# A change to a kernel

A Trainium2 kernel in raw Bass. Each change is traced through the code before it is run; then its result is given, and at the end why.

## The inputs

The reference program's inputs, by name, type and shape:

~~~text
x: float32 [8, 256, 128]
ctx_1024: float32 [8, 256, 128]
mask_Bx1xSxS2_ik1: int32 [8, 1, 256, 256]
L0_attn_w_qkv: float32 [384, 128]
L0_attn_w_out: float32 [128, 128]
L0_attn_fc_code: float32 [1, 16, 2, 8]
L0_xattn_igate_kernel: float32 [384, 4]
L0_xattn_igate_bias: float32 [4]
L0_xattn_fgate_kernel: float32 [384, 4]
L0_xattn_fgate_bias: float32 [4]
L0_xattn_rms_scale: float32 [32]
L0_ffn_W_fc: float32 [512, 128]
L0_ffn_ln_w: float32 [512]
L0_ffn_ln_b: float32 [512]
L0_ffn_W_proj: float32 [128, 512]
L1_attn_norm_w: float32 [128]
L1_attn_norm_b: float32 [128]
L1_attn_in_w: float32 [256, 128]
L1_attn_in_b: float32 [256]
L1_attn_conv_w: float32 [128, 1, 3]
L1_attn_conv_b: float32 [128]
L1_attn_dt_w: float32 [64, 128]
L1_attn_dt_b: float32 [64]
L1_attn_b_w: float32 [64, 128]
L1_attn_b_b: float32 [64]
L1_attn_c_w: float32 [64, 128]
L1_attn_c_b: float32 [64]
L1_attn_a_log: float32 [64]
L1_attn_d: float32 [128]
L1_attn_out_w: float32 [128, 192]
L1_attn_out_b: float32 [128]
L1_xattn_Wk: float32 [128, 128]
L1_xattn_bk: float32 [128]
L1_xattn_Wq: float32 [128, 128]
L1_xattn_bq: float32 [128]
L1_xattn_Wv: float32 [128, 128]
L1_xattn_bv: float32 [128]
L1_xattn_W1: float32 [128, 512]
L1_xattn_b1: float32 [512]
L1_xattn_W2: float32 [512, 128]
L1_xattn_b2: float32 [128]
L1_ffn_W_in: float32 [21840, 128]
L1_ffn_b_in: float32 [21840]
L1_ffn_W_out: float32 [128, 21840]
L2_attn_Wq: float32 [128, 128]
L2_attn_Wk: float32 [128, 128]
L2_attn_Wv: float32 [128, 128]
L2_attn_Wo: float32 [128, 128]
L2_xattn_Wv: float32 [8, 8]
L2_xattn_Wk: float32 [8, 8]
L2_xattn_Wq: float32 [8, 8]
L2_xattn_Wo: float32 [128, 128]
L2_xattn_bo: float32 [128]
L2_ffn_router_w: float32 [128, 8]
L2_ffn_router_b: float32 [8]
L2_ffn_sw1: float32 [128, 256]
L2_ffn_sb1: float32 [256]
L2_ffn_sw2: float32 [256, 128]
L2_ffn_sb2: float32 [128]
L2_ffn_rw1: float32 [8, 128, 256]
L2_ffn_rb1: float32 [8, 256]
L2_ffn_rw2: float32 [8, 256, 128]
L2_ffn_rb2: float32 [8, 128]
L3_attn_W_dq: float32 [32, 128]
L3_attn_W_uq: float32 [128, 32]
L3_attn_W_dkv: float32 [32, 128]
L3_attn_W_uk: float32 [128, 32]
L3_attn_W_uv: float32 [128, 32]
L3_attn_W_o: float32 [128, 128]
L3_xattn_Wq1: float32 [128, 128]
L3_xattn_Wk1: float32 [128, 128]
L3_xattn_Wv1: float32 [128, 128]
L3_xattn_Wq2: float32 [128, 128]
L3_xattn_Wk2: float32 [128, 128]
L3_xattn_Wv2: float32 [128, 128]
L3_xattn_fc1_w: float32 [128, 128]
L3_xattn_fc1_b: float32 [128]
L3_xattn_fc2_w: float32 [128, 128]
L3_xattn_fc2_b: float32 [128]
L3_xattn_ln1_g: float32 [128]
L3_xattn_ln1_b: float32 [128]
L3_xattn_ln2_g: float32 [128]
L3_xattn_ln2_b: float32 [128]
L3_xattn_ln3_g: float32 [128]
L3_xattn_ln3_b: float32 [128]
L3_ffn_w_ln1: float32 [128]
L3_ffn_Wq: float32 [128, 1024]
L3_ffn_Wkva: float32 [128, 48]
L3_ffn_Wkvb: float32 [16, 512]
L3_ffn_Wo: float32 [1024, 128]
L3_ffn_w_ln2: float32 [128]
L3_ffn_Wgate: float32 [128, 8]
L3_ffn_expert_bias: float32 [8]
L3_ffn_Wg: float32 [8, 128, 64]
L3_ffn_Wu: float32 [8, 128, 64]
L3_ffn_Wd: float32 [8, 64, 128]
L3_ffn_sWg: float32 [1, 128, 64]
L3_ffn_sWu: float32 [1, 128, 64]
L3_ffn_sWd: float32 [1, 64, 128]
~~~

## The kernel

This version passes the check below. Parts that the changes do not touch are left out, as marked.

~~~python
from contextlib import ExitStack
import numpy as np
import concourse.bass as bass
from concourse import mybir
F32 = mybir.dt.float32
BF16 = mybir.dt.bfloat16
I32 = mybir.dt.int32
U32 = mybir.dt.uint32
ALU = mybir.AluOpType
ACT = mybir.ActivationFunctionType
AX = mybir.AxisListType
P = 128
B = 8
T = 256
D = 128
# ... lines 16 to 19 left out
SEQS = TILES * P // T
HALVES = T // P
LN_EPS = 1e-5
class Chain:
    def __init__(self, eng, sem, turn=0, per_turn=0):
        self.eng, self.sem, self.base, self.per_turn, self.n = eng, sem, turn * per_turn, per_turn, 0
# ... lines 26 to 43 left out
        last = v.bn_aggr(g.next_moments[:, n, :], g.x_stats[:, n, :])
    return last
def aggregate_behind(v, g, part, each):
    last = aggregate(v, g, range((part - 1) * each, part * each))
# ... lines 48 to 50 left out
    for k, of in enumerate((slice(0, NT - last), slice(NT - last, NT))):
# ... lines 52 to 60 left out
        last = v.tensor_scalar(dst[:, j, :], tiles_of(g.x, t, j), g.moments[:, n, 0:1].rearrange("p n o -> p (n o)"),
                               g.rstd[:, n], ALU.subtract, ALU.mult)
# ... lines 63 to 65 left out
        last = v.bn_stats(g.x_stats[:, bass.ds(t * TILES + j, 1), :].rearrange("p n s -> p (n s)"), tiles_of(g.x, t, j))
# ... lines 67 to 71 left out
        sb = lambda n, s, d=F32: ctx.enter_context(nc.sbuf_tensor("a0_" + n, s, d))
        ps = lambda n, s, d=F32: ctx.enter_context(nc.psum_tensor("a0_" + n, s, d))
        sem = lambda n: g.semaphore(nc, ctx, "a0_" + n)
# ... lines 75 to 88 left out
        mixT = sb("mixT", [P, COLS])
# ... lines 90 to 94 left out
        steps, mixed, w_made, w_ready = sem("steps"), sem("mixed"), sem("w_made"), sem("w_ready")
        xn_ready, xT_made, xnT_ready = sem("xn_ready"), sem("xT_made"), sem("xnT_ready")
# ... lines 97 to 102 left out
        pool_steps, denominator_ready, mix_summed = (
            sem(n) for n in ("pool_steps", "denominator_ready", "mix_summed"))
# ... lines 105 to 282 left out
    NH, HD = 4, 32
    V1 = HD + 1
    WIDE = T + P
    ALL = NT * P
    UNITS = B
    ROWS = UNITS * NH
    PIECES = 3
# ... lines 290 to 292 left out
        sb = lambda n, s, d=F32: ctx.enter_context(nc.sbuf_tensor("x0_" + n, s, d))
        ps = lambda n, s, d=F32: ctx.enter_context(nc.psum_tensor("x0_" + n, s, d))
        sem = lambda n: g.semaphore(nc, ctx, "x0_" + n)
# ... lines 296 to 300 left out
        ones, zeros = sb("ones", [ROWS, T]), sb("zeros", [ROWS, T])
# ... lines 302 to 319 left out
        steps, v_ready = sem("steps"), sem("v_ready")
        xn_ready, xT_made, xnT_ready, gates_made = sem("xn_ready"), sem("xT_made"), sem("xnT_ready"), sem("gates_made")
# ... lines 322 to 605 left out
        sb = lambda n, s, d=F32: ctx.enter_context(nc.sbuf_tensor("f0_" + n, s, d))
        ps = lambda n, s, d=F32: ctx.enter_context(nc.psum_tensor("f0_" + n, s, d))
        sem = lambda n: g.semaphore(nc, ctx, "f0_" + n)
# ... lines 609 to 611 left out
        hidden = sb("hidden", [P, NT, HID])
        hn = sb("hn", [P, 2, TILES, HID])
        h_stats, h_moments, h_rstd = sb("h_stats", [P, NT, 6]), sb("h_moments", [P, NT, 2]), sb("h_rstd", [P, NT])
        hT = sb("hT", [P, 2, CHUNKS, COLS])
# ... lines 616 to 620 left out
        xn_ready, xT_made, xnT_ready, h_made, gelu_ready = (
            sem(n) for n in ("xn_ready", "xT_made", "xnT_ready", "h_made", "gelu_ready"))
# ... lines 623 to 626 left out
        steps = sem("steps")
# ... lines 628 to 782 left out
def layer1_state_space(nc, g, w):
# ... lines 784 to 786 left out
    with ExitStack() as ctx:
        sb = lambda n, s, d=F32: ctx.enter_context(nc.sbuf_tensor("a1_" + n, s, d))
        ps = lambda n, s, d=F32: ctx.enter_context(nc.psum_tensor("a1_" + n, s, d))
        sem = lambda n: g.semaphore(nc, ctx, "a1_" + n)
# ... lines 791 to 800 left out
        ps_t, ps_x, ps_z, ps_dtc, ps_b = (ps(n, [P, COLS]) for n in ("ps_t", "ps_x", "ps_z", "ps_dtc", "ps_b"))
        ps_o = ps("ps_o", [P, TILES, D])
        prep, pool_steps, rate_exp, act_steps = sem("prep"), sem("pool_steps"), sem("rate_exp"), sem("act_steps")
        power_ready, root_ready, factor_ready, w_ready = sem("power_ready"), sem("root_ready"), sem("factor_ready"), sem("w_ready")
        x_ready, summed, stats_taken = sem("x_ready"), sem("summed"), sem("stats_taken")
        xn_ready, xT_made, xnT_ready, xz_made, proj_ready, zT_ready, gates_made = (
            sem(n) for n in ("xn_ready", "xT_made", "xnT_ready", "xz_made", "proj_ready", "zT_ready", "gates_made"))
# ... lines 808 to 859 left out
            step(v.tensor_copy(bias_rows[0:1, :], w["out_b"]))
            step(v.tensor_tensor(b_rest[:, 0, :], w["out_b"], bias_rows[0:1, :], ALU.subtract))
# ... lines 862 to 990 left out
def attention16(nc, g, w, name, tag, scale, from_x, causal, values_from_x=False, tail=None):
    NH, HD = 16, 8
    PIECES = 3
    PRODUCTS = ((0, 0), (1, 0), (2, 0), (0, 1), (1, 1), (0, 2))
    STEP = 8
    STACK = STEP * HD
    MAX_ROW = len(PRODUCTS)
    V1 = 32
    WIDE = T + P if causal else 2 * T
    PAIRS = NH // 2
    UNITS = B
    ALL = UNITS * PAIRS
    SIDE = 4
# ... lines 1004 to 1019 stand in the diff
        minus_max = sb("minus_max", [P, 2, HALVES, NH])
        max_rest, max_pieces = sb("max_rest", [NH, 2, T]), sb("max_pieces", [NH, 2, PIECES, T], BF16)
        probs, sumsT = sb("probs", [P, HELD, 2, WIDE]), sb("sumsT", [P, 2, T])
        inverse, mixed = sb("inverse", [P, HALVES, SIDE]), sb("mixed", [P, 2, HALVES, NH, HD])
        mixT = sb("mixT", [P, UNITS, T]) if tail else None
        hT = sb("hT", [P, 2, 4, COLS]) if tail == "mlp" else None
        if causal:
            eyes, masks = sb("eyes", [P, 2, P], BF16), sb("masks", [P, 2, 4, P], BF16)
        else:
            ident16 = sb("ident16", [P, P], BF16)
            mask_int = sb("mask_int", [P, 2, 2, HALVES, T], I32)
            masks = sb("masks", [P, RINGS, 2, HALVES, T], BF16)
        ps_s, ps_z = ps("ps_s", [P, 2, 2, 512]), ps("ps_z", [P, 2, 512])
        ps_o, ps_p = ps("ps_o", [P, 512]), ps("ps_p", [P, 512])
        const_ready, cleared, max_keys_ready, ones_ready = (
            sem(n) for n in ("const_ready", "cleared", "max_keys_ready", "ones_ready"))
        constant_rows = [sem(f"constant_rows{ring}") for ring in range(RINGS)]
        xn_ready, xT_made, q_made, k_made, v_made, split = (
# ... lines 1038 to 1044 stand in the diff
            sem(n) for n in ("back_made", "inverted", "mixT_made", "y_made", "divided", "added", "stats_taken"))
# ... lines 1046 to 1055 stand in the diff
        mix_in, y_in = (lambda r, late=n: unit_at(r - late) for n in (14, 15))
        slots = range(FIRST, LAST)
        side_taken = {"maxima": maxima_taken, "mix": mix_taken, "y": y_taken, "tokens": tokens_taken, "q": q_taken, "k": k_taken, "v": v_taken}
        side_uses, sum_uses = [], []
        for slot in slots:
# ... lines 1061 to 1069 left out
        by_parts = lambda a: a.rearrange("p (j k) -> p j k", j=3)[:, 0::2, :]
        @block.sync
        def _(sp):
            def set_constant_rows(ring):
                sp.dma_start(keys[MAX_ROW::STEP, ring, :, :], max_keys[:, :]).then_inc(constant_rows[ring], 16)
                for dst in (queries, keys):
                    sp.dma_start(dst[MAX_ROW + 1::STEP, ring, :, :], zeros[:, :]).then_inc(constant_rows[ring], 16)
            def load_masks(u):
                if u >= 2:
                    sp.wait_ge(mask_ready, u - 1)
# ... lines 1080 to 1096 stand in the diff
                    sp.dma_start(queries[MAX_ROW + STEP * k::STACK, u % RINGS, :, :], max_pieces[:, u % 2, k, :])\
                      .then_inc(rows_stored[u % 2], 16)
            g.load_next(sp)
            sp.wait_ge(max_keys_ready, 2)
            set_constant_rows(0)
# ... lines 1102 to 1112 stand in the diff
        @block.gpsimd
        def _(pool):
            pool.memset(zeros[:, :], 0.0)
            pool.memset(max_keys[:, :], 0.0).then_inc(cleared, 1)
            pool.wait_ge(cleared, 1)
            pool.memset(max_keys[0:PIECES * PAIRS, :], 1.0).then_inc(max_keys_ready, 1)
            pool.memset(max_keys[STACK:STACK + PIECES * PAIRS, :], 1.0).then_inc(max_keys_ready, 1)
# ... lines 1120 to 1130 stand in the diff
                pool.tensor_tensor(part(2), left, part(1), ALU.subtract).then_inc(split, 1)
            def make_masks(u):
                pool.wait_ge(mask_loaded[u % 2], (u // 2 + 1) * 32)
                if u >= RINGS:
# ... lines 1135 to 1141 stand in the diff
                    split_in_three(k_in(slot), 1)
                if v_in(slot) is not None and not causal:
                    make_masks(v_in(slot))
            invert_deviations(pool, g, TILES if tail == "mlp" else HALVES)
        @block.vector
        def _(v):
# ... lines 1148 to 1191 left out
            def add(u):
                of = slice(u * HALVES, (u + 1) * HALVES)
                if u >= 1:
                    v.wait_ge(stats_taken, u)
# ... lines 1196 to 1201 stand in the diff
                    y = mixed[:, u % 2, :, :, :].rearrange("p j h d -> p j (h d)")
                last = v.tensor_tensor(g.x[:, of, :], g.x[:, of, :], y, ALU.add)
                last.then_inc(y_taken if tail else added, 1)
                v.wait_ge(y_taken if tail else added, u + 1)
# ... lines 1206 to 1209 left out
            v.wait_ge(g.loaded[name], 16)
            if causal:
                by_half = lambda m: w[m].rearrange("p (i k) -> p i k", i=2)
                v.tensor_copy(eyes[:, :, :], by_half("eyes"))
# ... lines 1214 to 1231 left out
            if tail == "mlp":
                for t in range(TURNS):
                    of = slice(t * TILES, (t + 1) * TILES)
                    if t >= 1:
# ... lines 1236 to 1241 stand in the diff
                    for n in range(t * TILES, (t + 1) * TILES):
# ... lines 1243 to 1248 left out
                aggregate(v, g, range((UNITS - 1) * HALVES, NT)).then_inc(g.aggregated, 1)
# ... lines 1250 to 1256 stand in the diff
                    pe.wait_ge(side_taken[side_uses[n - 1][0]], side_uses[n - 1][1] + 1)
                return ps_p[:, :]
            def take_sum_bank(kind, of):
                n = sum_uses.index((kind, of))
                if n >= 1:
                    before, which = sum_uses[n - 1]
                    pe.wait_ge(divided if before == "back" else sums_ready, which + 1)
# ... lines 1264 to 1277 left out
            def project_values(u):
                out = take_side_bank("v", u)
# ... lines 1280 to 1295 stand in the diff
                    pe.wait_ge(max_ready, r - 1)
                for half, out in enumerate((slice(0, P), slice(P, WIDE)) if causal else (slice(0, T), slice(T, WIDE))):
# ... lines 1298 to 1300 left out
            def shift(r):
                u, p = divmod(r, PAIRS)
                if p == 0:
                    pe.wait_ge(rows_stored[u % 2], (u // 2 + 1) * PIECES * 16)
                if r >= 1:
                    pe.wait_ge(exped, r)
                for half, out in enumerate((slice(0, T), slice(T, WIDE))):
                    n = out.stop - out.start
                    for i in range(2):
                        pe.matmul(ps_z[:, i, out], stack_of(keys, u, p, i, half * P, P), stack_of(queries, u, p, i, T - n, n),
                                  start=half == 0, stop=False)
# ... lines 1312 to 1321 stand in the diff
                                         start=False, stop=True)
                return last
            def weigh(n):
                u, group = divmod(n, GROUPS)
                out = take_sum_bank("weigh", n)
                pe.wait_ge(exped, 2 * n + 2)
                if group == 0:
                    pe.wait_ge(v_taken, u + 1)
                for half, (a, at) in enumerate(((0, 0), (P if causal else 0, T))):
                    for i in range(SIDE):
                        r = 2 * n + i // 2
                        last = pe.matmul(out[V1 * i:V1 * (i + 1), a:T], v_ones[:, u % KEPT, half, SIDE * group + i, :],
                                         probs[:, r % HELD, i % 2, at:at + T - a], start=half == 0, stop=half == 1)
                last.then_inc(weighed, 1)
            def turn_maxima(u):
# ... lines 1337 to 1343 stand in the diff
# ... lines 1344 to 1353 left out
            def project_out(u):
                out = take_side_bank("y", u)
# ... lines 1356 to 1363 stand in the diff
                if slot < 0:
# ... lines 1365 to 1370 stand in the diff
                    shift(r)
                if pair_at(slot) is not None:
                    score(slot)
                if not causal and unit_at(slot) is not None:
                    pe.wait_ge(mask_ready, unit_at(slot) + 1)
                if pair_at(r) is not None:
                    hide(ps_z, r // PAIRS, 1).then_inc(shifted, 1)
                if pair_at(slot) is not None:
                    hide(ps_s[:, slot % 2, :, :], slot // PAIRS, 0).then_inc(scored, 1)
# ... lines 1380 to 1397 left out
            def up(t):
                for c in range(4):
                    if t >= 1:
                        pe.wait_ge(gelu_ready, (t - 1) * 4 + c + 1)
                    pe.matmul(ps_s[:, c // 2, c % 2, :], w["w1"][:, c * P:(c + 1) * P],
                              mixT[:, t * SEQS:(t + 1) * SEQS, :].rearrange("p s k -> p (s k)"), start=True, stop=True).then_inc(up_made, 1)
            def down(t):
# ... lines 1405 to 1407 left out
# ... lines 1408 to 1415 stand in the diff
                pe.wait_ge(mix_taken, UNITS)
# ... lines 1417 to 1422 left out
        def _(a):
# ... lines 1424 to 1443 left out
            def take_probs(r):
                a.wait_ge(shifted, r + 1)
                if r >= HELD:
                    a.wait_ge(weighed, (r - HELD) // 2 + 1)
                a.activation(probs[:, r % HELD, :, :], ps_z[:, :, 0:WIDE], ACT.Exp, scale=scale).then_inc(exped, 1)
            def take_sums(n):
# ... lines 1450 to 1452 left out
# ... lines 1453 to 1463 stand in the diff
                    take_sums(sums_in(r))
                if pair_at(r) is not None:
# ... lines 1466 to 1492 left out
        sb = lambda n, s, d=F32: ctx.enter_context(nc.sbuf_tensor("a3_" + n, s, d))
        sem = lambda n: g.semaphore(nc, ctx, "a3_" + n)
# ... lines 1495 to 1526 left out
def layer2_attention(nc, g, w):
    SCALE = D ** -0.5
    WIDE = T + P
    with ExitStack() as ctx:
        sb = lambda n, s, d=F32: ctx.enter_context(nc.sbuf_tensor("a2_" + n, s, d))
        ps = lambda n, s, d=F32: ctx.enter_context(nc.psum_tensor("a2_" + n, s, d))
        sem = lambda n: g.semaphore(nc, ctx, "a2_" + n)
# ... lines 1534 to 1536 left out
        minus_max, sums, inverse = sb("minus_max", [P, TILES]), sb("sums", [P, TILES]), sb("inverse", [P, TILES])
        probs, probsT = sb("probs", [P, TILES, T]), sb("probsT", [P, SEQS, WIDE])
        ps_t, ps_qk, ps_v = ps("ps_t", [P, COLS]), ps("ps_qk", [P, 2, COLS]), ps("ps_v", [P, TILES, D])
        ps_s, ps_pT = ps("ps_s", [P, TILES, T]), ps("ps_pT", [P, SEQS, 512])
# ... lines 1541 to 1719 left out
def top_two(v, step, scratch, probs, top, rest, chosen):
    E = chosen.shape[2]
    v.memset(scratch[:, :], 0.0)
    for j in range(TILES):
        last = v.max(top[:, j, :], probs[:, j, 0:E])
# ... lines 1725 to 1728 left out
        last = v.match_replace(rest[:, j, :], top[:, j, :], probs[:, j, :], -2.0)
# ... lines 1730 to 1738 left out
        sb = lambda n, s, d=F32: ctx.enter_context(nc.sbuf_tensor("f2_" + n, s, d))
        ps = lambda n, s, d=F32: ctx.enter_context(nc.psum_tensor("f2_" + n, s, d))
        sem = lambda n: g.semaphore(nc, ctx, "f2_" + n)
# ... lines 1742 to 1744 left out
        probs, rest = sb("probs", [P, TILES, E + 6]), sb("rest", [P, TILES, E + 6])
        chosenT = sb("chosenT", [E, COLS])
        hT = sb("hT", [P, 4, COLS])
# ... lines 1748 to 1751 left out
            sem(n) for n in ("xn_ready", "xT_made", "xnT_ready", "routed", "shifted", "exped", "chosen_ready",
                             "chosenT_made", "chosenT_ready", "up_made", "gelu_ready", "down_made", "added", "steps", "padded"))
# ... lines 1754 to 1887 left out
        sb = lambda n, s, d=F32: ctx.enter_context(nc.sbuf_tensor("x3_" + n, s, d))
        ps = lambda n, s, d=F32: ctx.enter_context(nc.psum_tensor("x3_" + n, s, d))
        sem = lambda n: g.semaphore(nc, ctx, "x3_" + n)
# ... lines 1891 to 1894 left out
        hidden, mask = sb("hidden", [P, 2, T]), sb("mask", [P, 2, HALVES, T])
        scores, probsT = sb("scores", [P, 2, HALVES, T]), sb("probsT", [P, 2, 512])
        minus_max, sums, inverse = (sb(n, [P, UNITS * HALVES]) for n in ("minus_max", "sums", "inverse"))
        stats, moments = sb("stats", [P, UNITS * HALVES, 6]), sb("moments", [P, UNITS * HALVES, 2])
        rstd, exponent = sb("rstd", [P, UNITS * HALVES]), sb("exponent", [P, HALVES])
        hT = sb("hT", [P, 2, T])
        ps_t, ps_a, ps_v, ps_p, ps_z, ps_c = (ps(n, [P, 512]) for n in ("ps_t", "ps_a", "ps_v", "ps_p", "ps_z", "ps_c"))
        ps_s = ps("ps_s", [P, 2, HALVES, T])
# ... lines 1903 to 1919 left out
        for slot in SLOTS:
# ... lines 1921 to 1947 left out
                pool.tensor_tensor(mask[:, i % 2, :, :], w["causal"].rearrange("p (j k) -> p j k", j=HALVES), both, ALU.add)\
# ... lines 1949 to 2068 left out
            def transpose(n):
                kind, u = ITEMS[n]
                pe.wait_ge(ready[kind], u + 1)
                if n >= 1:
                    pe.wait_ge(tT_ready, n)
                for half in range(HALVES):
                    last = pe.transpose(ps_t[:, half * P:(half + 1) * P], tokens[:, u * HALVES + half, :], g.ident)
                last.then_inc(tT_made, 1)
# ... lines 2077 to 2229 left out
    ALL = sum(CHUNKS)
# ... lines 2231 to 2236 left out
        sb = lambda n, s, d=F32: ctx.enter_context(nc.sbuf_tensor("f1_" + n, s, d))
        ps = lambda n, s, d=F32: ctx.enter_context(nc.psum_tensor("f1_" + n, s, d))
        sem = lambda n: g.semaphore(nc, ctx, "f1_" + n)
# ... lines 2240 to 2248 left out
        rows = sb("rows", [P, PLACES, TREES, ROW])
# ... lines 2250 to 2255 left out
            sem(n) for n in ("xn_ready", "xT_made", "xnT_ready", "in_made", "act_ready", "masked", "mT_made", "mT_ready",
                             "index_ready", "dots_ready", "low_ready", "scaled", "dense_summed", "summed", "dense_added",
                             "stats_taken", "steps"))
# ... lines 2259 to 2600 left out
def layer3_rotary(nc, g, w, hid, hid_stats):
    NH, PLAIN, HD, LATENTS = 16, 32, 64, 16
    PAIRS = NH // 2
    WIDE = T + P
    UNITS = B
    ALL = UNITS * PAIRS
    SIDE = 4
    MAX_ROW = LATENTS
    LAG, AHEAD = 3, 4
    BEHIND = PAIRS + LAG
    FIRST, LAST = -9, ALL + BEHIND + PAIRS + 1
    RINGS, HELD = 3, 4
    with ExitStack() as ctx:
# ... lines 2614 to 2620 stand in the diff
        keys, k_swapped = sb("keys", [P, RINGS, T]), sb("k_swapped", [P, T])
        queries, q_swapped = sb("queries", [P, RINGS, PAIRS, T]), sb("q_swapped", [P, 2, T])
        latents = sb("latents", [P, RINGS, HALVES, PLAIN])
        minus_max, max_rows = sb("minus_max", [P, 2, HALVES, NH]), sb("max_rows", [NH, 2, T])
        probs, sumsT = sb("probs", [P, HELD, 2, WIDE]), sb("sumsT", [P, 2, T])
        inverse, mixed = sb("inverse", [P, HALVES, SIDE]), sb("mixed", [P, 2, HALVES, NH * LATENTS])
        mixedT = sb("mixedT", [P, HALVES, 2, P])
        ps_s, ps_z = ps("ps_s", [P, 2, 512]), ps("ps_z", [P, 2, 512])
        ps_o, ps_b, ps_p = ps("ps_o", [P, 512]), ps("ps_b", [P, 512]), ps("ps_p", [P, 2, 512])
        const_ready, cleared, w_made, w_ready = sem("const_ready"), sem("cleared"), sem("w_made"), sem("w_ready")
# ... lines 2631 to 2636 left out
        scored, max_ready, maxima_made, rows_copied, rows_stored = (
            sem(n) for n in ("scored", "max_ready", "maxima_made", "rows_copied", "rows_stored"))
# ... lines 2639 to 2645 stand in the diff
        scaled_in, features_in, keys_in, latents_in = (lambda slot, early=e: unit_at(slot + early) for e in (9, 8, 6, 5))
        maxima_in = lambda slot: unit_at(slot - PAIRS)
# ... lines 2648 to 2662 left out
        taken = lambda kind, of: projection_taken[place(kind, of)]
# ... lines 2664 to 2670 stand in the diff
            for u in range(UNITS):
                sp.wait_ge(rows_copied, u + 1)
                for of_pair in range(2):
                    row = MAX_ROW + HD * of_pair
                    sp.dma_start(queries[row:row + 1, u % RINGS, :, :],
                                 max_rows[PAIRS * of_pair:PAIRS * (of_pair + 1), u % 2, :]).then_inc(rows_stored, 16)
# ... lines 2677 to 2712 left out
        def _(v):
# ... lines 2714 to 2742 left out
            def rotate_queries(r):
                src = ps_p[:, place("queries", r), 0:T]
# ... lines 2745 to 2748 left out
                if u >= RINGS:
                    v.wait_ge(shifted, r - RINGS * PAIRS + 1)
                v.tensor_tensor(queries[:, u % RINGS, r % PAIRS, :], src, w["cos_q"], ALU.mult)
                v.stream_shuffle(q_swapped[:, r % 2, :], src, SWAP).then_inc(taken("queries", r), 1)
            def take_maxima(r):
                u, p = divmod(r, PAIRS)
                v.wait_ge(scored, r + 1)
                if p == 0 and u >= 2:
                    v.wait_ge(maxima_made, u - 1)
# ... lines 2758 to 2763 stand in the diff
                of = ps_b[:, 0:T].rearrange("p (j i d) -> p j i d", j=HALVES, i=SIDE)
# ... lines 2765 to 2784 left out
            for slot in slots:
                r = slot - BEHIND
                if slot == FIRST + 1:
                    v.wait_ge(w_made, 8)
                    v.tensor_copy(w_q[:, :, 0:LATENTS], ps_o[:, 0:NH * LATENTS].rearrange("p (h r) -> p h r", h=NH))
# ... lines 2790 to 2795 stand in the diff
                    divide(back_in(r))
# ... lines 2797 to 2804 left out
        def _(pe):
            pe.wait_ge(g.loaded["L3_ffn"], 16)
            for j in range(4):
                rows = slice(PLAIN * j, PLAIN * (j + 1))
# ... lines 2809 to 2854 left out
            def score(r):
# ... lines 2856 to 2860 left out
                for out, q, n in ((slice(0, P), 0, P), (slice(P, WIDE), P, T)):
                    for i in range(2):
                        rows = slice(HD * i, HD * (i + 1))
                        pe.matmul(ps_s[:, i, out], queries[rows, u % RINGS, p, q:q + P], keys[rows, u % RINGS, 0:n],
                                  start=q == 0, stop=False)
            def shift(r):
                u, p = divmod(r, PAIRS)
                if p == 0:
                    pe.wait_ge(rows_stored, 32 * (u + 1))
                if r >= 1:
                    pe.wait_ge(exped, r)
# ... lines 2872 to 2882 stand in the diff
                        last = pe.matmul(by_parts(banks[:, i, 0:WIDE])[:, :, skip:skip + n], halves16[rows, part * P:(part + 1) * P], mask,
                                         start=False, stop=part == 1)
# ... lines 2885 to 2891 stand in the diff
                for half, (a, at) in enumerate(((0, 0), (P, T))):
# ... lines 2893 to 2897 left out
            def turn_maxima(u):
# ... lines 2899 to 2905 stand in the diff
# ... lines 2906 to 2924 left out
            for slot in slots:
                r = slot - BEHIND
                if slot < 0 or PAIRS <= slot < BEHIND:
# ... lines 2928 to 2937 stand in the diff
# ... lines 2938 to 3007 left out
def layer3_routed(nc, g, w, hid, hid_stats):
    E, HIDDEN, CHUNKS = 8, 64, 5
    ALL = E * HIDDEN
    WIDTH = (E + 1) * HIDDEN
    with ExitStack() as ctx:
        sb = lambda n, s, d=F32: ctx.enter_context(nc.sbuf_tensor("e3_" + n, s, d))
        ps = lambda n, s, d=F32: ctx.enter_context(nc.psum_tensor("e3_" + n, s, d))
# ... lines 3015 to 3205 left out
LAYER_NAMES = list(LAYERS)
def layouts(a):
# ... lines 3208 to 3240 left out
    one = lambda name: a[name].reshape(-1, 1)
    line = lambda name: a[name].reshape(1, -1)
# ... lines 3243 to 3252 left out
    bias_cols = lambda x: for_stacks(np.asarray(x).reshape(1, -1)).T
    none = np.zeros(P, f)
    q_i, k_i = i[:, None], i[None, :]
    hide = lambda seen: np.where(seen, 0, -1e30).astype(f)
    by_halves = lambda m: np.concatenate([np.concatenate([half, half], axis=0) for half in (m[0:64], m[64:])], axis=1)
    eyes = by_halves(np.eye(P, dtype=f))
# ... lines 3259 to 3269 stand in the diff
        for h in range(16):
            full[8 * h:8 * h + 8, 8 * h:8 * h + 8] = np.asarray(m).T
# ... lines 3272 to 3278 stand in the diff
        "wq": a["L2_attn_Wq"], "wk": a["L2_attn_Wk"], "wvT": a["L2_attn_Wv"].T, "wo": a["L2_attn_Wo"], "mask": hide(causal),
# ... lines 3280 to 3295 left out
    late = np.where(key_index[None, None, :] <= (np.arange(2)[None, :, None] * P + i[:, None, None]), 0, -1e30).astype(f)
# ... lines 3297 to 3309 left out
    for d in (3, 2, 1, 0):
        m = level(w_out, d)
        for c in range(0, len(m), P):
            part = np.zeros((P, D), f)
# ... lines 3314 to 3317 left out
    out["L1_ffn"] = {
        "in": np.concatenate([level(w_in, d).T for d in order], axis=1),
        "bias": row(np.concatenate([level(b_in, d).T for d in order], axis=1)),
        "out": np.concatenate(outs, axis=1), "ranks": row(np.tile(np.arange(FAN, 0, -1).astype(f), TILES * TREES)),
# ... lines 3322 to 3330 left out
    for h in range(4):
        kvb_blocks[:, h, :, h, :] = kvb.reshape(latent, 4, 4, 32)[:, :, h, :].transpose(1, 2, 0)
# ... lines 3333 to 3339 stand in the diff
    angle = np.outer(np.arange(T, dtype=f), freqs).astype(f).T
    cos, sin = np.ones((64, T), f), np.zeros((64, T), f)
    cos[32:] = np.repeat(np.cos(angle), 2, axis=0)
    sin[32:] = np.repeat(np.sin(angle), 2, axis=0) * np.tile([[-1], [1]], (rope // 2, 1))
# ... lines 3344 to 3346 left out
    downs3.reshape(10, 64, P)[0:9] = list(L3f("Wd")) + list(L3f("sWd"))
    out["L3_ffn"] = {
# ... lines 3349 to 3355 stand in the diff
        "down": downs3.reshape(5, P, P).transpose(1, 0, 2).reshape(P, 5 * P),
    }
    return out
def packed(parts):
    where, cols, at = {}, [], 0
# ... lines 3361 to 3368 left out
def arrays_of(inputs, names):
    a = {k: np.asarray(v) for k, v in inputs.items()}
    arrays, where = {}, {}
# ... lines 3372 to 3389 left out
class Shared:
    def __init__(self):
        self.semaphores = []
    def semaphore(self, nc, ctx, name):
# ... lines 3394 to 3396 left out
def build(nc, dram, where, out, names):
    with ExitStack() as ctx:
# ... lines 3399 to 3424 left out
        g.loaded["context"] = ctx.enter_context(nc.semaphore("loaded_context"))
# ... lines 3426 to 3443 left out
        for i, name in enumerate(names):
# ... lines 3445 to 3447 left out
            with ExitStack() as measured:
                g.aggregated, g.variance_shifted, g.rstd_made = (
                    g.semaphore(nc, measured, f"{name}_{n}") for n in ("aggregated", "variance_shifted", "rstd_made"))
# ... lines 3451 to 3467 left out
~~~

## The check

Each version is built for the chip and then run in the instruction-level simulator with its race detector on. The run must end, and the outputs must be finite and agree with the reference within bounds. A version can fail by a data race, a semaphore race, a deadlock, NaN or inf, wrong values, a read of memory that it has not written, or a refusal by the build. The simulator fills memory that was never written with NaN and refuses most reads of bytes that still belong to an earlier tile.

## Change 1, to the kernel above

~~~diff
--- before.py
+++ after.py
@@ -1004,16 +1004,17 @@
     GROUPS = NH // SIDE
     LAG = 4
     BEHIND = PAIRS + LAG
-    FIRST, LAST = -PAIRS - 5, ALL + BEHIND + PAIRS + 4
+    FIRST, LAST = -PAIRS - 7, ALL + BEHIND + PAIRS + 4
     RINGS, HELD, KEPT = 4, 4, 4
     STACK_DMAS = 2 * len(PRODUCTS) + 1
+    SEEN = ((slice(0, P), slice(STACK, P)), (slice(0, STACK), slice(0, P)))
     with ExitStack() as ctx:
         sb = lambda n, s, d=F32: ctx.enter_context(nc.sbuf_tensor(tag + n, s, d))
         ps = lambda n, s, d=F32: ctx.enter_context(nc.psum_tensor(tag + n, s, d))
         sem = lambda n: g.semaphore(nc, ctx, tag + n)
         xn, xnT = sb("xn", [P, HALVES, D]), sb("xnT", [P, T])
         rest = sb("rest", [P, 2, T])
-        pieces = sb("pieces", [P, 2, PIECES, T], BF16)
+        pieces = sb("pieces", [P, 2, 2, PIECES, T], BF16)
         queries, keys = (sb(n, [P, RINGS, PAIRS, T], BF16) for n in ("queries", "keys"))
         zeros, max_keys = sb("zeros", [P, T], BF16), sb("max_keys", [P, T], BF16)
         v_ones = sb("v_ones", [P, KEPT, HALVES, NH, V1])
@@ -1038,7 +1039,7 @@
             sem(n) for n in ("xn_ready", "xT_made", "q_made", "k_made", "v_made", "split"))
         tokens_taken, q_taken, k_taken, v_taken, maxima_taken, mix_taken, y_taken = (
             sem(n) for n in ("tokens_taken", "q_taken", "k_taken", "v_taken", "maxima_taken", "mix_taken", "y_taken"))
-        stacked, rows_stored = ([sem(f"{n}{b}") for b in range(2)] for n in ("stacked", "rows_stored"))
+        stacked, rows_stored = ([sem(f"{n}{b}") for b in range(of)] for n, of in (("stacked", RINGS), ("rows_stored", 2)))
         scored, max_ready, maxima_made, max_split = (sem(n) for n in ("scored", "max_ready", "maxima_made", "max_split"))
         shifted, exped, weighed, sums_ready = sem("shifted"), sem("exped"), sem("weighed"), sem("sums_ready")
         back_made, inverted, mixT_made, y_made, divided, added, stats_taken = (
@@ -1046,10 +1047,12 @@
         steps, pool_steps = sem("steps"), sem("pool_steps")
         mask_loaded, mask_ready = [sem(f"mask_loaded{b}") for b in range(2)], sem("mask_ready")
         up_made, gelu_ready, mlp_made, mlp_added = (sem(n) for n in ("up_made", "gelu_ready", "mlp_made", "mlp_added"))
+        bias_added = sem("bias_added")
         block = ctx.enter_context(nc.Block())
         unit_at = lambda n: n // PAIRS if n % PAIRS == 0 and 0 <= n < ALL else None
         pair_at = lambda n: n if 0 <= n < ALL else None
-        norm_in, tokens_in, q_in, k_in, v_in = (lambda slot, early=e: unit_at(slot + early) for e in (13, 12, 11, 10, 9))
+        norm_in, tokens_in, q_in, k_in, v_in = (lambda slot, early=e: unit_at(slot + early) for e in (15, 14, 13, 12, 10))
+        queries_out, keys_out = (lambda slot, early=e: unit_at(slot + early) for e in (11, 8))
         maxima_in = lambda slot: unit_at(slot - PAIRS)
         group_in = lambda r, late: (r - late) // 2 if r % 2 == late % 2 and 0 <= (r - late) // 2 < ALL // 2 else None
         weighed_in, sums_in, back_in = (lambda r, late=n: group_in(r, late) for n in (2, 3, 5))
@@ -1080,17 +1083,18 @@
                 for i, which in enumerate((g.mask_qk, g.mask_kq)):
                     sp.dma_start(mask_int[:, u % 2, i, :, :], which[u * HALVES:(u + 1) * HALVES, :, :].rearrange("n p k -> p n k"))\
                       .then_inc(mask_loaded[u % 2], 16)
-            def stack(u):
-                for which, dst in enumerate((queries, keys)):
-                    sp.wait_ge(split, 2 * u + which + 1)
-                    if which == 0:
-                        if u >= RINGS:
-                            sp.wait_ge(shifted, (u - RINGS + 1) * PAIRS)
-                        sp.dma_start(queries[MAX_ROW::STEP, u % RINGS, :, :], zeros[:, :]).then_inc(stacked[u % 2], 16)
-                    if which == 1 and u == 0:
-                        continue
-                    for slot, of in enumerate(PRODUCTS):
-                        sp.dma_start(dst[slot::STEP, u % RINGS, :, :], pieces[:, which, of[which], :]).then_inc(stacked[u % 2], 16)
+            def send(u, which, dst):
+                for slot, of in enumerate(PRODUCTS):
+                    sp.dma_start(dst[slot::STEP, u % RINGS, :, :], pieces[:, u % 2, which, of[which], :]).then_inc(stacked[u % RINGS], 16)
+            def stack_queries(u):
+                if u >= RINGS:
+                    sp.wait_ge(shifted, (u - RINGS + 1) * PAIRS)
+                sp.dma_start(queries[MAX_ROW::STEP, u % RINGS, :, :], zeros[:, :]).then_inc(stacked[u % RINGS], 16)
+                sp.wait_ge(split, 2 * u + 1)
+                send(u, 0, queries)
+            def stack_keys(u):
+                sp.wait_ge(split, 2 * u + 2)
+                send(u, 1, keys)
             def store_rows(u):
                 sp.wait_ge(max_split, u + 1)
                 for k in range(PIECES):
@@ -1102,11 +1106,13 @@
             for slot in slots:
                 if norm_in(slot) is not None and not causal:
                     load_masks(norm_in(slot))
+                if queries_out(slot) is not None:
+                    stack_queries(queries_out(slot))
                 if maxima_in(slot) is not None:
                     store_rows(maxima_in(slot))
-                if v_in(slot - 1) is not None:
-                    stack(v_in(slot - 1))
-                if v_in(slot - 1) == 0:
+                if keys_out(slot) is not None and keys_out(slot) > 0:
+                    stack_keys(keys_out(slot))
+                if keys_out(slot) == 0:
                     for ring in range(1, RINGS):
                         set_constant_rows(ring)
                     tidy(sp, g)
@@ -1120,11 +1126,11 @@
             pool.wait_ge(max_keys_ready, 2)
             step = Chain(pool, pool_steps)
             def split_in_three(u, which):
-                part = lambda k: pieces[:, which, k, :]
+                part = lambda k: pieces[:, u % 2, which, k, :]
                 left = rest[:, which, :]
                 pool.wait_ge((q_taken, k_taken)[which], u + 1)
-                if u >= 1:
-                    pool.wait_ge(stacked[(u - 1) % 2], ((u - 1) // 2 + 1) * STACK_DMAS * 16)
+                if u >= 2:
+                    pool.wait_ge(stacked[(u - 2) % RINGS], ((u - 2) // RINGS + 1) * STACK_DMAS * 16)
                 step(pool.tensor_copy(part(0), left))
                 step(pool.tensor_tensor(left, left, part(0), ALU.subtract))
                 step(pool.tensor_copy(part(1), left))
@@ -1135,7 +1141,16 @@
                     pool.wait_ge(shifted, (u - RINGS + 1) * PAIRS)
                 pool.tensor_scalar(masks[:, u % RINGS, :, :, :], mask_int[:, u % 2, :, :, :], 0.0, -1e20, ALU.is_equal, ALU.mult)\
                     .then_inc(mask_ready, 1)
+            def add_bias(u):
+                of = slice(u * HALVES, (u + 1) * HALVES)
+                if u == 0:
+                    pool.wait_ge(g.loaded[name], 16)
+                pool.wait_ge(xn_ready, u + 1)
+                pool.tensor_tensor(g.x[:, of, :], g.x[:, of, :], w["out_b"].rearrange("p (o d) -> p o d", o=1).broadcast_to([P, HALVES, D]),
+                                   ALU.add).then_inc(bias_added, 1)
             for slot in slots:
+                if tail and v_in(slot - 1) is not None:
+                    add_bias(v_in(slot - 1))
                 if q_in(slot) is not None:
                     split_in_three(q_in(slot), 0)
                 if k_in(slot) is not None:
@@ -1196,6 +1211,7 @@
                     aggregate_behind(v, g, u, HALVES)
                 if tail:
                     v.wait_ge(y_made, u + 1)
+                    v.wait_ge(bias_added, u + 1)
                     y = ps_p[:, 0:T].rearrange("p (j d) -> p j d", j=HALVES)
                 else:
                     v.wait_ge(divided, GROUPS * (u + 1))
@@ -1236,6 +1252,7 @@
                         v.wait_ge(stats_taken, t)
                         aggregate_behind(v, g, t, TILES)
                     v.wait_ge(mlp_made, t + 1)
+                    v.wait_ge(bias_added, (t + 1) * SEQS)
                     v.tensor_tensor(g.x[:, of, :], g.x[:, of, :], (ps_p, ps_o)[t % 2][:, :].rearrange("p (j d) -> p j d", j=TILES),
                                     ALU.add).then_inc(mlp_added, 1)
                     v.wait_ge(mlp_added, t + 1)
@@ -1250,7 +1267,6 @@
         @block.tensor
         def _(pe):
             pe.wait_ge(g.loaded[name], 16)
-            pe.wait_ge(const_ready, 1)
             def take_side_bank(kind, of):
                 n = side_uses.index((kind, of))
                 if n >= 1:
@@ -1280,16 +1296,14 @@
                 src = xnT[:, :] if values_from_x else context_of(u)
                 for half in range(HALVES):
                     at = slice(half * P, (half + 1) * P)
-                    last = pe.matmul(out[:, at], src[:, at], w["v"], start=True, stop="v_bias" not in w)
-                    if "v_bias" in w:
-                        last = pe.matmul(out[:, at], g.ones[0:1, 0:P], w["v_bias"], start=False, stop=True)
+                    last = pe.matmul(out[:, at], src[:, at], w["v"], start=True, stop=True)
                 last.then_inc(v_made, 1)
             def stack_of(of, u, p, i, at, n):
                 return of[STACK * i:STACK * (i + 1), u % RINGS, p, at:at + n]
             def score(r):
                 u, p = divmod(r, PAIRS)
                 if p == 0:
-                    pe.wait_ge(stacked[u % 2], (u // 2 + 1) * STACK_DMAS * 16)
+                    pe.wait_ge(stacked[u % RINGS], (u // RINGS + 1) * STACK_DMAS * 16)
                     if u < RINGS:
                         pe.wait_ge(constant_rows[u], 48)
                 if r >= 2:
@@ -1312,10 +1326,11 @@
             def hide(banks, u, kind):
                 if causal:
                     for part in range(2):
+                        at = SEEN[kind][part]
                         for i in range(2):
                             rows = slice(STACK * i, STACK * (i + 1))
-                            last = pe.matmul(by_parts(banks[:, i, 0:WIDE]), eyes[rows, part, :],
-                                             masks[rows, part, 2 * kind:2 * kind + 2, :], start=False, stop=part == 1)
+                            last = pe.matmul(by_parts(banks[:, i, 0:WIDE])[:, :, at], eyes[rows, part, :],
+                                             masks[rows, part, 2 * kind:2 * kind + 2, at], start=False, stop=part == 1)
                 else:
                     for i in range(2):
                         last = pe.matmul(banks[:, i, :], ident16[:, :], masks[:, u % RINGS, kind, :, :].rearrange("p j k -> p (j k)"),
@@ -1337,7 +1352,7 @@
                 out = take_side_bank("maxima", u)
                 pe.wait_ge(max_ready, (u + 1) * PAIRS)
                 for half in range(HALVES):
-                    last = pe.matmul(out[0:NH, half * P:(half + 1) * P], minus_max[:, u % 2, half, :], g.ident, start=True, stop=True)
+                    last = pe.transpose(out[0:NH, half * P:(half + 1) * P], minus_max[:, u % 2, half, :], g.ident)
                 last.then_inc(maxima_made, 1)
             def turn_back(n):
                 out = take_sum_bank("back", n)
@@ -1356,8 +1371,7 @@
                 pe.wait_ge(mix_taken, u + 1)
                 for half in range(HALVES):
                     at = slice(half * P, (half + 1) * P)
-                    pe.matmul(out[:, at], mixT[:, u, at], w["out"], start=True, stop=False)
-                    last = pe.matmul(out[:, at], g.ones[0:1, 0:P], w["out_b"], start=False, stop=True)
+                    last = pe.matmul(out[:, at], mixT[:, u, at], w["out"], start=True, stop=True)
                 last.then_inc(y_made, 1)
             for slot in slots:
                 r = slot - BEHIND
@@ -1365,6 +1379,7 @@
                     fill_wait(pe, g, ps_s[:, 0, 0, :], 512, 3)
                 if slot == 0:
                     fill_wait(pe, g, ps_s[:, 0, 0, :], 512, 12)
+                    pe.wait_ge(const_ready, 1)
                 if PAIRS <= slot <= BEHIND:
                     fill_wait(pe, g, ps_z[:, 0, :], 512, 5)
                 if pair_at(r) is not None:
@@ -1408,8 +1423,7 @@
                 for j in range(TILES):
                     out = (ps_p, ps_o)[t % 2][:, j * P:(j + 1) * P]
                     for c in range(4):
-                        pe.matmul(out, hT[:, t % 2, c, j * P:(j + 1) * P], w["w2"][:, c * P:(c + 1) * P], start=c == 0, stop=False)
-                    last = pe.matmul(out, g.ones[0:1, 0:P], w["out_b"], start=False, stop=True)
+                        last = pe.matmul(out, hT[:, t % 2, c, j * P:(j + 1) * P], w["w2"][:, c * P:(c + 1) * P], start=c == 0, stop=c == 3)
                 last.then_inc(mlp_made, 1)
             if tail == "mlp":
                 pe.wait_ge(max_ready, ALL)
@@ -1453,11 +1467,14 @@
                 a.activation(sumsT[:, n % 2, :], ps_o[:, 0:T], ACT.Copy).then_inc(sums_ready, 1)
             def take_mixed(u):
                 a.wait_ge(mixT_made, u + 1)
-                a.activation(mixT[:, u, :], ps_p[:, 0:T], ACT.Copy).then_inc(mix_taken, 1)
+                if "v_bias" in w:
+                    a.activation(mixT[:, u, :], ps_p[:, 0:T], ACT.Identity, bias=w["v_bias"]).then_inc(mix_taken, 1)
+                else:
+                    a.activation(mixT[:, u, :], ps_p[:, 0:T], ACT.Copy).then_inc(mix_taken, 1)
             def stack_first_keys():
                 a.wait_ge(split, 2)
                 for slot, of in enumerate(PRODUCTS):
-                    a.dma_start(keys[slot::STEP, 0, :, :], pieces[:, 1, of[1], :]).then_inc(stacked[0], 16)
+                    a.dma_start(keys[slot::STEP, 0, :, :], pieces[:, 0, 1, of[1], :]).then_inc(stacked[0], 16)
             for slot in slots:
                 r = slot - BEHIND
                 if sums_in(r) is not None:
@@ -2614,7 +2631,7 @@
         sb = lambda n, s, d=F32: ctx.enter_context(nc.sbuf_tensor("r3_" + n, s, d))
         ps = lambda n, s, d=F32: ctx.enter_context(nc.psum_tensor("r3_" + n, s, d))
         sem = lambda n: g.semaphore(nc, ctx, "r3_" + n)
-        halves16 = sb("halves16", [P, 5 * P], BF16)
+        halves16 = sb("halves16", [P, 3 * P + HD], BF16)
         w_q, w_vo = sb("w_q", [P, NH, HD]), sb("w_vo", [P, 2, D])
         power, rms, exponent, factor = (sb(n, [P, NT]) for n in ("power", "rms", "exponent", "factor"))
         scaled, featuresT = sb("scaled", [P, HALVES, D]), sb("featuresT", [P, 2, T])
@@ -2639,7 +2656,7 @@
         shifted, exped, weighed, sums_ready = sem("shifted"), sem("exped"), sem("weighed"), sem("sums_ready")
         back_made, inverted, mixT_made, y_made, back_taken, summed = (
             sem(n) for n in ("back_made", "inverted", "mixT_made", "y_made", "back_taken", "summed"))
-        pool_steps, steps = sem("pool_steps"), sem("steps")
+        pool_steps, steps, limited = sem("pool_steps"), sem("steps"), sem("limited")
         block = ctx.enter_context(nc.Block())
         unit_at = lambda n: n // PAIRS if n % PAIRS == 0 and 0 <= n < ALL else None
         pair_at = lambda n: n if 0 <= n < ALL else None
@@ -2664,7 +2681,7 @@
         by_parts = lambda a: a.rearrange("p (j k) -> p j k", j=3)[:, 0::2, :]
         column = lambda a, n: a[:, n:n + 1]
         SWAP = [i ^ 1 for i in range(32)]
-        PARTS = (((2 * P, 0, P), (3 * P, HD, HD)), ((3 * P + HD, 0, HD), (4 * P, 0, P)))
+        PARTS = ((2 * P, 0, P), (3 * P, HD, HD))
         @block.sync
         def _(sp):
             tidy(sp, g)
@@ -2758,6 +2775,11 @@
                 peaks = minus_max[:, u % 2, :, p:p + PAIRS + 1:PAIRS]
                 v.tensor_reduce(peaks[:, 0, :], ps_s[:, :, 0:P], AX.X, ALU.max, negate=True)
                 v.tensor_reduce(peaks[:, 1, :], ps_s[:, :, P:WIDE], AX.X, ALU.max, negate=True).then_inc(max_ready, 1)
+            def limit(r):
+                late = w["limit"].rearrange("p (o j k) -> p o j k", o=1, j=1).broadcast_to([P, 2, 2, P])
+                diagonal = probs[:, r % HELD, :, :].rearrange("p i (j k) -> p i j k", j=3)[:, :, 0::2, :]
+                v.wait_ge(exped, r + 1)
+                v.tensor_tensor(diagonal, diagonal, late, ALU.min).then_inc(limited, 1)
             def divide(n):
                 u = n // (NH // SIDE)
                 at = n % (NH // SIDE) * SIDE * LATENTS
@@ -2790,6 +2812,8 @@
                     v.tensor_copy(w_vo[:, :, :], ps_b[:, 0:2 * D].rearrange("p (c d) -> p c d", c=2)).then_inc(w_ready, 1)
                 if scaled_in(slot) is not None:
                     scale_tokens(scaled_in(slot))
+                if pair_at(r - 1) is not None:
+                    limit(r - 1)
                 if pair_at(slot) is not None:
                     take_maxima(slot)
                 if back_in(r) is not None:
@@ -2872,11 +2896,12 @@
                 for out, k, q in ((slice(0, T), 0, 0), (slice(T, WIDE), P, P)):
                     for i in range(2):
                         rows = slice(HD * i, HD * (i + 1))
-                        pe.matmul(ps_z[:, i, out], keys[rows, u % RINGS, k:k + P], queries[rows, u % RINGS, p, q:T],
-                                  start=q == 0, stop=False)
-            def hide(banks, kind):
+                        last = pe.matmul(ps_z[:, i, out], keys[rows, u % RINGS, k:k + P], queries[rows, u % RINGS, p, q:T],
+                                         start=q == 0, stop=q > 0)
+                last.then_inc(shifted, 1)
+            def hide(banks):
                 for part in range(2):
-                    at, skip, n = PARTS[kind][part]
+                    at, skip, n = PARTS[part]
                     for i in range(2):
                         rows = slice(HD * i, HD * (i + 1))
                         mask = halves16[rows, at:at + n].rearrange("p (o k) -> p o k", o=1).broadcast_to([HD, 2, n])
@@ -2885,7 +2910,7 @@
                 return last
             def weigh(n):
                 u = n // (NH // SIDE)
-                pe.wait_ge(exped, 2 * n + 2)
+                pe.wait_ge(limited, 2 * n + 2)
                 pe.wait_ge(sums_ready, n)
                 if n == 0:
                     pe.wait_ge(cleared, 3)
@@ -2899,7 +2924,7 @@
                 out = take_back_bank("maxima", u)
                 pe.wait_ge(max_ready, (u + 1) * PAIRS)
                 for half in range(HALVES):
-                    last = pe.matmul(out[0:NH, half * P:(half + 1) * P], minus_max[:, u % 2, half, :], g.ident, start=True, stop=True)
+                    last = pe.transpose(out[0:NH, half * P:(half + 1) * P], minus_max[:, u % 2, half, :], g.ident)
                 last.then_inc(maxima_made, 1)
             def turn_back(n):
                 out = take_back_bank("back", n)
@@ -2928,10 +2953,9 @@
                     fill_wait(pe, g, ps_z[:, 0, :], 512, 3)
                 if pair_at(r) is not None:
                     shift(r)
-                    hide(ps_z, 1).then_inc(shifted, 1)
                 if pair_at(slot) is not None:
                     score(slot)
-                    hide(ps_s, 0).then_inc(scored, 1)
+                    hide(ps_s).then_inc(scored, 1)
                 if maxima_in(slot) is not None:
                     turn_maxima(maxima_in(slot))
                 if back_in(r) is not None:
@@ -3259,11 +3283,11 @@
     strict0, strict = (k_i < q_i) | ((q_i == 0) & (k_i == 0)), k_i < q_i
     out["L1_xattn"] = {
         "q": for_stacks(a["L1_xattn_Wq"]), "k": for_stacks(a["L1_xattn_Wk"]), "v": a["L1_xattn_Wv"],
-        "q_bias": bias_cols(a["L1_xattn_bq"]), "k_bias": bias_cols(a["L1_xattn_bk"]), "v_bias": line("L1_xattn_bv"),
+        "q_bias": bias_cols(a["L1_xattn_bq"]), "k_bias": bias_cols(a["L1_xattn_bk"]), "v_bias": one("L1_xattn_bv"),
         "mask0": by_halves(hide(strict0)), "mask1": by_halves(hide(strict)), "mask0T": by_halves(hide(strict0.T)),
         "mask1T": by_halves(hide(strict.T)), "eyes": eyes,
         "w1": a["L1_xattn_W1"], "b1": col(a["L1_xattn_b1"]),
-        "w2": a["L1_xattn_W2"].reshape(4, P, P).transpose(1, 0, 2).reshape(P, 512), "out_b": line("L1_xattn_b2"),
+        "w2": a["L1_xattn_W2"].reshape(4, P, P).transpose(1, 0, 2).reshape(P, 512), "out_b": row(a["L1_xattn_b2"]),
     }
     def diagonal(m):
         full = np.zeros((P, P), f)
@@ -3272,7 +3296,7 @@
         return full
     out["L2_xattn"] = {
         "q": for_stacks(diagonal(a["L2_xattn_Wq"])), "k": for_stacks(diagonal(a["L2_xattn_Wk"])), "v": diagonal(a["L2_xattn_Wv"]),
-        "q_bias": bias_cols(none), "k_bias": bias_cols(none), "out": a["L2_xattn_Wo"].T, "out_b": line("L2_xattn_bo"),
+        "q_bias": bias_cols(none), "k_bias": bias_cols(none), "out": a["L2_xattn_Wo"].T, "out_b": row(a["L2_xattn_bo"]),
     }
     causal = k_i <= q_i
     out["L2_attn"] = {
@@ -3333,7 +3357,7 @@
     HEAD_ROWS = 4 * latent
     twice = lambda m: np.concatenate([m, m], axis=0)
     eye, hidden = np.eye(P, dtype=f), hide(causal)
-    halves = np.concatenate([twice(m) for m in (eye[0:64], eye[64:], hidden[0:64], hidden[64:, 64:], hidden.T[0:64, 0:64], hidden.T[64:])], axis=1)
+    halves = np.concatenate([twice(m) for m in (eye[0:64], eye[64:], hidden[0:64], hidden[64:, 64:])], axis=1)
     k_one = np.zeros((P, 1), f)
     k_one[[latent, 64 + latent]] = 1
     freqs = (1.0 / np.float32(100000.0) ** (np.arange(0, rope, 2, dtype=f) / rope)).astype(f)
@@ -3349,7 +3373,7 @@
         "q": L3f("Wq"), "kva": kva_wide.reshape(P, P), "kvb_blocks": kvb_blocks.transpose(1, 2, 0, 3, 4).reshape(P, 4 * HEAD_ROWS),
         "q_plainT": q_plainT.reshape(P, 4 * P), "kvbT": kvbT.reshape(P, 4 * latent),
         "cos_k": np.tile(cos, (2, 1)), "sin_k": np.tile(sin, (2, 1)),
-        "cos_q": np.tile(cos, (2, 1)) / 8, "sin_q": np.tile(sin, (2, 1)) / 8, "halves": halves, "k_one": k_one,
+        "cos_q": np.tile(cos, (2, 1)) / 8, "sin_q": np.tile(sin, (2, 1)) / 8, "halves": halves, "limit": np.where(causal.T, 3e38, 0).astype(f), "k_one": k_one,
         "o": L3f("Wo").reshape(16, 64, P)[:, 0:32].reshape(4, P, P).transpose(1, 0, 2).reshape(P, 512),
         "ln1": one("L3_ffn_w_ln1"), "ln2": one("L3_ffn_w_ln2"), "router": L3f("Wgate"), "router_b": row(a["L3_ffn_expert_bias"]),
         "gate": pairs(list(L3f("Wg")) + list(L3f("sWg"))), "up": pairs(list(L3f("Wu")) + list(L3f("sWu"))),
~~~

### Trace

1. The hunks in order.
- Attention16 shape: `FIRST` moves from -13 to -15, `SEEN` is new, and `pieces` gains an outer 2 (3072 to 6144 bytes a partition).
- `stacked` becomes four semaphores, `bias_added` is new, and the early offsets become 15, 14, 13, 12, 10, with `queries_out` 11 and `keys_out` 8.
- SP: `stack` splits into `stack_queries` and `stack_keys`, and the zeros DMA comes before the `split` wait.
- Pool: `split_in_three` waits for unit u-2, and `add_bias` writes `g.x`.
- Vector: two `bias_added` waits.
- PE: `const_ready` moves to slot 0, bias matmuls go, `hide` is clipped, and `turn_maxima` transposes.
- ACT: `take_mixed` adds `v_bias`, and the first keys come from `pieces[:, 0, 1, ...]`.
- Rotary: `halves16` is 448 wide, `shift` is unmasked, and the vector `limit` with semaphore `limited` clips `probs`.
- Host: `v_bias`, `out_b`, `halves` and `limit` layouts.

2. Clipped masks. Do `SEEN` columns drop any hidden place? STACK = 64. Kind 0 has queries on rows and hides k >= q. Rows 0..63 use columns 0:128. Rows 64..127 hide only from column 64, and `slice(STACK, P)` is 64:128. Kind 1 has keys on rows and hides q <= k: rows 0..63 need columns 0:64, rows 64..127 need 0:128. The strict0 exception only unhides (0,0). Out and mask are both [.., 2, n]. PE matmuls finish in program order, so the last matmul's increment covers all.

3. `stacked` counts. Per unit there is one zeros DMA, 6 query DMAs and 6 key DMAs: 13 = `STACK_DMAS`, so 208. For u = 0 the keys come from ACT on `stacked[0]`, also 6. For u = 4 `score` waits (4//4+1)*208 = 416 on `stacked[0]`; for u = 7, 416 on `stacked[3]`.

4. Can increments of u+4 mix with waits for u? The zeros DMA of u+4 waits `shifted` >= (u+1)*8, which follows `score` of unit u, whose wait saw 208. Pool waits for u in both splits of u+2. SP has already passed `stack_keys(u+3)`, at slot 8u+16, with `split` >= 2u+8, before `stack_queries(u+4)` at slot 8u+21. Pool reached that value after its waits in u+2. Both waits therefore come before the new increments.

5. Does the early zeros DMA read unwritten `zeros`, or overwrite live rows? SP waits `max_keys_ready` 2 at its start and already sends `zeros` in `set_constant_rows(0)` behind it. Pool's memset of `zeros` precedes `cleared`, on which Pool waits. For u >= 4 the ring's last reader is `shift` of u-4, covered by `shifted` >= (u-3)*8. `stack_keys(u)` has no such wait, but SP ran `stack_queries(u)` before it.

6. `pieces` reuse. Unit 2 writes half 0 after `stacked[0]` >= 208, which counts all landed DMAs of unit 0, ACT's included. Unit 7 writes half 1 after `stacked[1]` >= 416, that of unit 5. The Trainium skill's DMA page says only the full 16 means the data landed; the full totals 208 and 416, with the order of step 4, keep that here.

7. SP order, deadlock? At slot 8v+8 SP does `store_rows(v)` and then `stack_keys(v+2)`. At slot 8v+13 `stack_queries(v+3)` waits `shifted` >= 8v, whose last pair is shifted at PE slot 8v+11 and needs `store_rows(v-1)`, long issued. Pool's key split for v+2 is at slot 8v+4 and needs `stacked` of unit v, sent by slot 8v-8. No cycle in the printed lines.

8. Side bank. By slot mod 8: maxima 0, mix and tokens 2, y and q 3, k 4, v 6. Mix now shares a slot with tokens, and y with q, which was not so before (tokens 4, q 5, k 6, v 7). If the `side_uses` order within a slot, or ACT's and Vector's order, disagrees with PE's calls, PE would wait on a bank whose taker comes later. The list lines 1061 to 1069 and the PE calls are left out; the dictionary order maxima, mix, y, tokens, q, k, v is the only hint. This stays the main unseen risk.

9. `v_ones`: V of u is at slot 8u-10. The last weigh of u-4 has n = 4(u-3)-1, at r = 8(u-3), slot 8u-12. It comes earlier, so the lead of two slots remains.

10. `add_bias`. Could Pool change `g.x` before normalisation reads it? `pool.wait_ge(xn_ready, u + 1)` follows that read if `xn_ready` counts units, as the name and T-wide `xn` suggest. Vector's add waits `bias_added` u+1, or (t+1)*SEQS = 2, 4, 6, 8 for the MLP. Tiles 2u, 2u+1 match t*4..t*4+3. Pool waits `g.loaded[name]` before the first read of `out_b`. The operand is [P,1,D] broadcast to [P,2,D], all in SBUF, so legal for Pool. `row` already fills per-partition weights such as `router_b`; its definition is left out.

11. Removed bias matmuls: `project_out` and `project_values` now start and stop in one. `down` runs c = 0..3 with start at 0 and stop at 3; groups run one after another, so a later clear of bits hurts nobody. Moving `v_bias` past the division is exact because the weights sum to one. `mixT` has features on partitions, so [P,1] is the right bias shape. ACT reads it behind `mixT_made`, which follows PE's `g.loaded` wait.

12. `const_ready` at slot 0: `eyes`, `masks` and `ident16` are first read in `hide`, at slot 0 after the wait. The transposes use `g.ident`, [128,16] in and [16,128] out, fp32 both ways, the same orientation as the matmul.

13. Rotary clip. `probs` rows are keys; blocks are k0q0, k0q1, k1q1, so `0::2` picks both diagonals. `limit` holds 3e38 where k <= q, else 0, so min zeroes the future. The sums are formed in `weigh`, after the clip. Could the unmasked exp overflow? It takes a future score about 88 above the row's maximum. Queries carry a factor of 1/8, so such a gap is unlikely.

14. Order of `limited`. Vector limits pair r-1 after `exped` >= r. ACT rewrites slot r%4 only after `weighed`, and `weigh` waits `limited` 2n+2. Does PE stall? With weigh at r = 2n+2, pair 2n+1 is clipped in that same slot before `take_maxima`, needing only the exp of the preceding slot. The rotary lag is left out; attention16 uses 2. Vector's last r-1 is ALL-1 at slot ALL+BEHIND, below `LAST`.

15. `shift`: first matmul per bank start=True, second start=False into cleared columns, so it overwrites. `halves16` is 2*128+128+64 = 448 columns; PARTS reach 3P+64 = 448. The host array is 448 too. `limit` adds 128 columns while `halves` loses 192. Attention16 grows by 3 KiB; the total cannot be formed.

16. Weighing. No fault follows from the printed lines. The riskiest new access is Pool's write of `g.x`, closed by `pool.wait_ge(xn_ready, u + 1)` and `v.wait_ge(bias_added, u + 1)`. What remains is the same-slot order of the side bank, which would appear as a deadlock. The forecast is a pass.

Verdict before the run: it passes the check (chance of passing: 73 in 100).

### Result

The version passed the check. It also gave the right result on a Trainium2 chip.

## Why change 1 passed

A near version failed with a semaphore race:

~~~text
SemaphoreRace: SP (I-2524) increments semaphore 138:x1_stacked0 from 208 to 224 and is not ordered after PE (I-3396)'s wait for it >= 208, which can be met by SP (I-2458) (incremented it to 16), SP (I-2460) (incremented it to 32), SP (I-2461) (incremented it to 48), SP (I-2462) (incremented it to 64), SP (I-2463) (incremented it to 80), SP (I-2464) (incremented it to 96), Activation (I-5293) (incremented it to 112), SP (I-2465) (incremented it to 128), Activation (I-5294) (incremented it to 144), Activation (I-5295) (incremented it to 160), Activation (I-5296) (incremented it to 176), Activation (I-5297) (incremented it to 192), Activation (I-5298) (incremented it to 208) and also by SP (I-2 [cut]
~~~

From that version to this one:

~~~diff
--- before.py
+++ after.py
@@ -1040,5 +1040,5 @@
         tokens_taken, q_taken, k_taken, v_taken, maxima_taken, mix_taken, y_taken = (
             sem(n) for n in ("tokens_taken", "q_taken", "k_taken", "v_taken", "maxima_taken", "mix_taken", "y_taken"))
-        stacked, rows_stored = ([sem(f"{n}{b}") for b in range(2)] for n in ("stacked", "rows_stored"))
+        stacked, rows_stored = ([sem(f"{n}{b}") for b in range(of)] for n, of in (("stacked", RINGS), ("rows_stored", 2)))
         scored, max_ready, maxima_made, max_split = (sem(n) for n in ("scored", "max_ready", "maxima_made", "max_split"))
         shifted, exped, weighed, sums_ready = sem("shifted"), sem("exped"), sem("weighed"), sem("sums_ready")
@@ -1086,9 +1086,9 @@
             def send(u, which, dst):
                 for slot, of in enumerate(PRODUCTS):
-                    sp.dma_start(dst[slot::STEP, u % RINGS, :, :], pieces[:, u % 2, which, of[which], :]).then_inc(stacked[u % 2], 16)
+                    sp.dma_start(dst[slot::STEP, u % RINGS, :, :], pieces[:, u % 2, which, of[which], :]).then_inc(stacked[u % RINGS], 16)
             def stack_queries(u):
                 if u >= RINGS:
                     sp.wait_ge(shifted, (u - RINGS + 1) * PAIRS)
-                sp.dma_start(queries[MAX_ROW::STEP, u % RINGS, :, :], zeros[:, :]).then_inc(stacked[u % 2], 16)
+                sp.dma_start(queries[MAX_ROW::STEP, u % RINGS, :, :], zeros[:, :]).then_inc(stacked[u % RINGS], 16)
                 sp.wait_ge(split, 2 * u + 1)
                 send(u, 0, queries)
@@ -1131,5 +1131,5 @@
                 pool.wait_ge((q_taken, k_taken)[which], u + 1)
                 if u >= 2:
-                    pool.wait_ge(stacked[u % 2], (u // 2) * STACK_DMAS * 16)
+                    pool.wait_ge(stacked[(u - 2) % RINGS], ((u - 2) // RINGS + 1) * STACK_DMAS * 16)
                 step(pool.tensor_copy(part(0), left))
                 step(pool.tensor_tensor(left, left, part(0), ALU.subtract))
@@ -1304,5 +1304,5 @@
                 u, p = divmod(r, PAIRS)
                 if p == 0:
-                    pe.wait_ge(stacked[u % 2], (u // 2 + 1) * STACK_DMAS * 16)
+                    pe.wait_ge(stacked[u % RINGS], (u // RINGS + 1) * STACK_DMAS * 16)
                     if u < RINGS:
                         pe.wait_ge(constant_rows[u], 48)
~~~

The easiest place to break is the early DMA in `stack_queries`: it increments `stacked` before `sp.wait_ge(split, 2 * u + 1)`. A unit sends 13 DMAs, so `score` of unit 0 waits for 208.

In the near version `stacked[u % 2]` put units 0 and 2 on one semaphore. The message lists 7 SP and 6 Activation increments up to 208, then SP I-2524 going to 224: likely unit 2's zeros DMA. For u = 2, `if u >= RINGS` skips the `shifted` wait, and SP reaches the call at slot 5, with no wait on PE's score of unit 0. So that increment could help meet PE's wait while a DMA of unit 0 is in flight. The rule is the message's; the Trainium skill's DMA page gives the same hazard for two DMAs in flight on one semaphore.

Here `stacked[u % RINGS]` gives units 0 to 3 a semaphore each. Unit 4 is the next on `stacked[0]`, and its zeros DMA follows `sp.wait_ge(shifted, (u - RINGS + 1) * PAIRS)`, that is 8, which PE reaches only after its wait for 208.

The kernel before the change also had two semaphores, but `store_rows(0)` stood before `stack(2)` in slot 8, and its `max_split` wait likely follows unit 0's scores; the `max_split` chain is partly left out.

The trace in hindsight. The forecast was right. Step 4 decided it: unit u+4's zeros DMA waits for `shifted` >= (u+1)*8, which follows PE's wait for unit u, and Pool's waits come before SP passes `stack_keys(u+3)`. Steps 3 and 6 give the matching counts, 208 and 416, which recount correctly.

Step 16 ranked the `g.x` write and the side bank above `stacked`, where the near version failed. Step 8 rested on the left-out `side_uses` order, step 10 on the meaning of `xn_ready` and on `row`, and step 14 on a left-out lag. The pass settles these for the simulator's check, and the chip run gave right results.

To carry over. When a DMA that increments a shared semaphore is moved ahead of the waits that used to precede it, check for each wait on that semaphore that the next unit's first increment is ordered after it or after the increments that it counts, and count how many units share the semaphore.
